# A change to a kernel

A Trainium2 kernel in Tile for eight cores. Each change is traced through the code before it is run; then its result is given, and at the end why.

## The inputs

From the reference program:

~~~python
kernel_name = 'mk_flamingo_gated_d1_seqx_r4_5e74d6'
~~~

The reference program's inputs, by name, type and shape, before any split over the cores:

~~~text
x: bfloat16 [4, 512, 512]
ctx_2048: bfloat16 [4, 512, 512]
g_xattn: bfloat16 [1]
g_ffn: bfloat16 [1]
L0_xattn_w: bfloat16 [512]
L0_xattn_u: bfloat16 [512]
L0_ffn_ln1_w: bfloat16 [512]
L0_ffn_ln2_w: bfloat16 [512]
L0_ffn_Wq: bfloat16 [512, 512]
L0_ffn_Wk: bfloat16 [512, 512]
L0_ffn_Wv: bfloat16 [512, 512]
L0_ffn_Wo: bfloat16 [512, 512]
L0_ffn_A: bfloat16 [512, 16]
L0_ffn_B: bfloat16 [16, 2048]
L0_ffn_W_in_base: bfloat16 [2048, 512]
L0_ffn_W_up_base: bfloat16 [2048, 512]
L0_ffn_W_down: bfloat16 [512, 2048]
~~~

## The kernel

This version passes the check below. Lines that stand in the diff are not repeated here, as marked.

~~~python
import math
from contextlib import ExitStack
import concourse.bass as bass
import concourse.tile as tile
from concourse import mybir
from concourse.libnrt import (
    PhysicalAddress,
    get_dma_mask_from_physical,
    logical_to_physical_core_id,
)
from concourse.masks import make_identity
BF = mybir.dt.bfloat16
F32 = mybir.dt.float32
ACTF = mybir.ActivationFunctionType
ALU = mybir.AluOpType
AX = mybir.AxisListType
POOL = mybir.EngineType.Pool
PAIR_AXES = ("core_a", "core_b")
# ... lines 19 to 38 stand in the diff
    return logical_to_physical_core_id(base + rank, arm.node_id_4, trn_type="TRN2")
def _send(tc, cc, plan, after=None):
    for arm in tc.SwitchCoreId([POOL]):
        me = arm.logical % 8
# ... lines 43 to 52 stand in the diff
            pa = PhysicalAddress.from_phys(dst_phys)
            transfers.append(
                bass.RemoteDMATransfer(
                    dma_engine_mask=mask,
                    srcs=[src],
                    dsts=[bass.Dst(dst, rid=pa.rid, pnc=pa.pnc, write_sem=sem.sem)],
                    alu_op=bass.HOSTGEN_ALU_COPY,
                )
            )
        if transfers:
            cc.remote_dma_fused(transfers)
        if after is not None:
            after(me)
def kernel(tc, ins, outs):
    nc = tc.nc
    out = outs[0]
    V, S, G, T = nc.vector, nc.scalar, nc.gpsimd, nc.tensor
    with ExitStack() as es:
        big = es.enter_context(tc.sbuf_pool(name="big", bufs=1))
        wk = es.enter_context(tc.sbuf_pool(name="wk", bufs=2))
        ps = es.enter_context(tc.psum_pool(name="ps", bufs=2))
# ... lines 74 to 116 stand in the diff
        ident = bt([128, 128], BF, "ident")
        G.memset(ident[:], 0.0)
        G.affine_select(out=ident[:], in_=ident[:], pattern=[[-1, 128]], compare_op=ALU.not_equal,
                        fill=1.0, base=0, channel_multiplier=1)
        epsb = bt([128, 1], F32, "epsb")
# ... lines 122 to 189 stand in the diff
            V.bn_stats(st[:, t], x_sb[:, t])
            V.bn_aggr(mv[:, t], st[:, t])
# ... lines 192 to 236 stand in the diff
                for j in range(4):
# ... lines 238 to 264 stand in the diff
            return wk.tile([128, 512], F32, name=name, tag="f32", bufs=12)
        def w_scan(ct):
            o = o_t[ct]
            V.tensor_tensor_scan(o[:, 1:513], vt[:, ct:ct + 1].to_broadcast([128, 512]), kT[:, ct], NEG, ALU.add, ALU.max)
            g = f32t("g")
            V.scalar_tensor_tensor(g[:], o[:, 0:512], vt[:, ct:ct + 1], kT[:, ct], ALU.add, ALU.subtract)
            W[ct]["g"] = g
        def w_a2(ct):
            d = W[ct]
            m2, m1 = f32t("m2"), f32t("m1")
            V.tensor_scalar(m2[:], d["g"][:], 0.0, None, ALU.max)
            V.tensor_scalar(m1[:], d["g"][:], 0.0, None, ALU.min)
            d["e2"], d["a2"] = f32t("e2"), f32t("a2_")
            S.activation(d["e2"][:], m2[:], ACTF.Exp, scale=-1.0)
            S.activation(d["a2"][:], m1[:], ACTF.Exp)
            d["ev2"] = f32t("ev2")
            G.tensor_tensor(d["ev2"][:], d["e2"][:], vT[:, ct], ALU.mult)
# ... lines 282 to 302 stand in the diff
            d["rd"] = f32t("rd")
            S.activation(d["rd"][:], ln[:], ACTF.Exp, scale=-1.0)
# ... lines 305 to 313 stand in the diff
            y = wk.tile([128, 512], BF, name="y")
            V.tensor_tensor(y[:], d["dn"][:, 1], d["rd"][:], ALU.mult)
            V.tensor_tensor(x1o[:, ct], y[:], xT[:, ct], ALU.add)
        def w_send(ct):
            sem = (sem_x0, sem_x1)[ct]
            def plan(me):
# ... lines 320 to 373 stand in the diff
        lv = f32t("lv")
        S.activation(lv[:], var[:], ACTF.Ln)
        sc = f32t("sc")
        S.activation(sc[:], lv[:], ACTF.Exp, scale=-0.5)
        scb = bt([128, 512], BF, "scb")
        S.activation(scb[:], lv[:], ACTF.Exp, scale=-0.5)
        xc = [bt([128, 2, 512], BF, f"xc{i}") for i in range(2)]
        xh_t = [bt([128, 2, 512], BF, f"xh{i}") for i in range(2)]
        def xh(dk):
            return xh_t[dk % 2][:, dk // 2]
        for ct in range(2):
            V.tensor_tensor(xc[ct][:], x1r[ct][:], mu[:].unsqueeze(1).to_broadcast([128, 2, 512]), ALU.subtract)
        qT = [bt([128, 512], BF, f"qT{g}") for g in range(2)]
        kTt = [bt([128, 512], BF, f"kT{g}") for g in range(2)]
        V.tensor_tensor(qT[0][:], qk0[:, 0], sc[:], ALU.mult)
        V.tensor_tensor(kTt[0][:], qk0[:, 1], sc[:], ALU.mult)
        for ct in range(2):
            V.tensor_tensor(xh_t[ct][:], xc[ct][:], scb[:].unsqueeze(1).to_broadcast([128, 2, 512]), ALU.mult)
        lr = f32t("lr")
# ... lines 393 to 399 stand in the diff
        zo = bt([128, 4, 256], BF, "zo")
        ST_OFF = {0: 0, 1: 512, 3: 896, 2: 1024}
        pTs = [None] * 4
        mxs = [None] * 4
# ... lines 404 to 413 stand in the diff
                    r = slice(32 * j, 32 * j + 32)
                    T.matmul(p[:, a, c0:c0 + n], lhsT=qT[g][r, qt * 128:(qt + 1) * 128], rhs=kTt[g][r, 0:n],
                             start=(c0 == 0), stop=False)
# ... lines 417 to 423 stand in the diff
                V.tensor_reduce(mm[hg][:, qt, col:col + 33:32], p[:, :, c0:c0 + n], axis=AX.X, op=ALU.max, negate=True)
        def max_t(hg):
            g, js = heads(hg)
            r = slice(32 * js[0], 32 * js[0] + 64)
            p = px([128, 512], BF, "mp")
            for qt in range(4):
                T.transpose(p[:, qt * 128:(qt + 1) * 128], mm[hg][:, qt], ident[:])
# ... lines 431 to 441 stand in the diff
                tot += n
                for a, j in enumerate(js):
                    r = slice(32 * j, 32 * j + 32)
                    T.matmul(p[:, a, c0:c0 + n], lhsT=kTt[g][r, kt * 128:(kt + 1) * 128], rhs=qT[g][r, kt * 128:512],
                             start=(c0 == 0), stop=False)
                for a, j in enumerate(js):
                    r = slice(32 * j, 32 * j + 32)
                    T.matmul(p[:, a, c0:c0 + n], lhsT=sel[r, :], rhs=mxs[hg][r, kt * 128:512],
                             start=False, stop=False)
# ... lines 451 to 458 stand in the diff
            g, js = heads(hg)
            pT = pTs[hg]
            p = px([128, 2, 4, 17], F32, "pvp")
            for a, j in enumerate(js):
                h = 4 * g + j
                for qt in range(4):
                    for kt in range(qt + 1):
                        c0 = ST_OFF[kt] + (qt - kt) * 128
                        T.matmul(p[:, a, qt], lhsT=pT[:, a, c0:c0 + 128], rhs=vaug[:, kt, h], start=(kt == 0), stop=(kt == qt))
            return p
        def pv_norm(hg, p):
            rl = wk.tile([128, 2, 4], F32, name="rl")
            V.reciprocal(rl[:], p[:, :, :, 16])
            att = wk.tile([128, 2, 4, 16], F32, name="att")
            V.tensor_tensor(att[:], p[:, :, :, 0:16], rl[:].unsqueeze(3).to_broadcast([128, 2, 4, 16]), ALU.mult)
            t = acc[hg % 2]
            if hg == 0:
                V.tensor_tensor(t[:], att[:, 0], att[:, 1], ALU.add)
            else:
# ... lines 478 to 506 stand in the diff
            for hh in range(2):
                zz = wk.tile([128, 512], BF, name="zz")
# ... lines 509 to 557 stand in the diff
            b, h = me // 2, me % 2
            return [(2 * b + e, at_r[:, h], at_s[:], sem_at, 8) for e in range(2)]
# ... lines 560 to 575 stand in the diff
        V.tensor_copy(mod[:, :, :, 0:16], mod1[:].unsqueeze(2).to_broadcast([128, 4, 4, 16]))
        p = px([128, 512], BF, "pmt")
        for t in range(4):
# ... lines 579 to 610 stand in the diff
        def send_part(i):
            S.activation(part[i][:], dps[i][:], ACTF.Copy)
            sem = (sem_p0, sem_p1)[i]
            def plan(me):
                return [(me ^ 1, pr[i][:], part[i][:], sem, 8)]
            _send(tc, cc, plan)
            cc.wait_inc(sem, 8, acquire=[pr[i][:]])
# ... lines 618 to 648 stand in the diff
~~~

## The check

Each version is built for the chip and then run in the instruction-level simulator with its race detector on. The run must end, and the outputs must be finite and agree with the reference within bounds. A version can fail by a data race, a semaphore race, a deadlock, NaN or inf, wrong values, a read of memory that it has not written, or a refusal by the build. The simulator fills memory that was never written with NaN and refuses most reads of bytes that still belong to an earlier tile. Tile gives a tile its slot at its first write; tiles of one tag take their slots in the order in which the code first writes them, while other ready work may be reordered; a deadlock over slots is found when the kernel is built.

## Change 1, to the kernel above

~~~diff
--- before.py
+++ after.py
@@ -19,20 +19,22 @@
 NEG = -1e38
 LN_EPS = 1e-5
 RMS_EPS = 1e-6
+SLICE_AXES = ("hbm", "core_a", "core_b")
 def input_shard_spec():
     return {
         "x": (PAIR_AXES, None, None),
         "ctx_2048": (PAIR_AXES, None, "hbm"),
         "L0_xattn_w": ("hbm",),
         "L0_xattn_u": ("hbm",),
-        "L0_ffn_Wq": ("hbm", None),
-        "L0_ffn_Wk": ("hbm", None),
-        "L0_ffn_Wv": ("hbm", None),
+        "L0_ffn_ln1_w": (PAIR_AXES,),
+        "L0_ffn_Wq": ("hbm", PAIR_AXES),
+        "L0_ffn_Wk": ("hbm", PAIR_AXES),
+        "L0_ffn_Wv": ("hbm", PAIR_AXES),
         "L0_ffn_Wo": (None, "hbm"),
-        "L0_ffn_B": (None, "hbm"),
-        "L0_ffn_W_in_base": ("hbm", None),
-        "L0_ffn_W_up_base": ("hbm", None),
-        "L0_ffn_W_down": (None, "hbm"),
+        "L0_ffn_B": (None, SLICE_AXES),
+        "L0_ffn_W_in_base": (SLICE_AXES, None),
+        "L0_ffn_W_up_base": (SLICE_AXES, None),
+        "L0_ffn_W_down": (None, SLICE_AXES),
     }
 def _phys(arm, rank):
     base = arm.logical - arm.logical % 8
@@ -43,10 +45,16 @@
         src_phys = _phys(arm, me)
         taken = 0
         transfers = []
+        todo = []
         for dst_rank, dst, src, sem, count in plan(me):
             dst_phys = _phys(arm, dst_rank)
-            free = get_dma_mask_from_physical(src_phys, dst_phys) & ~taken
-            pick = [e for e in range(16) if free >> e & 1][:count]
+            todo.append((get_dma_mask_from_physical(src_phys, dst_phys), dst_phys, dst, src, sem, count))
+        narrow = 0xFFFF
+        for t in todo:
+            narrow &= t[0]
+        for allowed, dst_phys, dst, src, sem, count in sorted(todo, key=lambda t: bin(t[0]).count("1")):
+            free = [e for e in range(16) if (allowed & ~taken) >> e & 1]
+            pick = sorted(free, key=lambda e: (narrow >> e & 1, e))[:count]
             assert len(pick) == count
             mask = sum(1 << e for e in pick)
             taken |= mask
@@ -74,43 +82,50 @@
         es.enter_context(tc.manual_schedule())
         def bt(shape, dt, name):
             return big.tile(shape, dt, name=name, tag=name)
-        def pa(shape, dt, name):
-            return ps.tile(shape, dt, name=name, tag="A", bufs=3)
+        def pS(shape, dt, name):
+            return ps.tile(shape, dt, name=name, tag="S", bufs=1)
+        def pT_(shape, dt, name):
+            return ps.tile(shape, dt, name=name, tag="T", bufs=1)
+        def pF(shape, dt, name):
+            return ps.tile(shape, dt, name=name, tag="F", bufs=2)
         def px(shape, dt, name):
             return ps.tile(shape, dt, name=name, tag="x", bufs=2)
+        S.preload_act_table_set("exp_and_others")
         x_sb = bt([128, 4, 512], BF, "x_sb")
         xo_sb = bt([128, 4, 256], BF, "xo_sb")
         c_sb = bt([128, 4, 256], BF, "c_sb")
-        vec = bt([12, 128], BF, "vec")
+        vec = bt([9, 128], BF, "vec")
         gx = bt([128, 2], BF, "gx")
         wo_n = bt([128, 4, 256], BF, "wo_n")
         a_n = bt([128, 4, 16], BF, "a_n")
-        wq_n = bt([128, 2, 512], BF, "wq_n")
-        wk_n = bt([128, 2, 512], BF, "wk_n")
-        wv_n = bt([128, 2, 512], BF, "wv_n")
-        win_n = bt([128, 8, 512], BF, "win_n")
-        wup_n = bt([128, 8, 512], BF, "wup_n")
-        wd_n = bt([128, 4, 1024], BF, "wd_n")
-        b4 = bt([128, 1024], BF, "b4")
+        wq_n = bt([128, 2, 128], BF, "wq_n")
+        wk_n = bt([128, 2, 128], BF, "wk_n")
+        wv_n = bt([128, 2, 128], BF, "wv_n")
+        win_n = bt([128, 2, 512], BF, "win_n")
+        wup_n = bt([128, 2, 512], BF, "wup_n")
+        wd_n = bt([128, 4, 256], BF, "wd_n")
         xr = ins["x"][0].rearrange("(t p) c -> p t c", p=128)
         for t in range(4):
             nc.sync.dma_start(out=x_sb[:, t], in_=xr[:, t])
+        nc.scalar.dma_start(out=c_sb[:], in_=ins["ctx_2048"][0].rearrange("(t p) c -> p t c", p=128))
         nc.scalar.dma_start(out=gx[:, 0:1], in_=ins["g_xattn"][:].unsqueeze(0).to_broadcast([128, 1]))
-        nc.scalar.dma_start(out=gx[:, 1:2], in_=ins["g_ffn"][:].unsqueeze(0).to_broadcast([128, 1]))
-        nc.scalar.dma_start(out=c_sb[:], in_=ins["ctx_2048"][0].rearrange("(t p) c -> p t c", p=128))
+        nc.scalar.dma_start(out=vec[0:2], in_=ins["L0_xattn_w"].rearrange("(t p) -> t p", p=128))
+        nc.scalar.dma_start(out=vec[2:4], in_=ins["L0_xattn_u"].rearrange("(t p) -> t p", p=128))
         pid = nc.sync.partition_id()
         half = nc.sync.snap(pid % 2)
         hoff = nc.sync.snap(half * 256)
         nc.sync.dma_start(out=xo_sb[:], in_=xr[:, :, bass.ds(hoff, 256)])
-        nc.scalar.dma_start(out=vec[0:2], in_=ins["L0_xattn_w"].rearrange("(t p) -> t p", p=128))
-        nc.scalar.dma_start(out=vec[2:4], in_=ins["L0_xattn_u"].rearrange("(t p) -> t p", p=128))
-        nc.scalar.dma_start(out=vec[4:8], in_=ins["L0_ffn_ln1_w"].rearrange("(t p) -> t p", p=128))
-        nc.scalar.dma_start(out=vec[8:12], in_=ins["L0_ffn_ln2_w"].rearrange("(t p) -> t p", p=128))
         nc.sync.dma_start(out=wq_n[:], in_=ins["L0_ffn_Wq"].rearrange("(t p) f -> p t f", p=128))
         nc.sync.dma_start(out=wk_n[:], in_=ins["L0_ffn_Wk"].rearrange("(t p) f -> p t f", p=128))
+        nc.sync.dma_start(out=vec[4:5], in_=ins["L0_ffn_ln1_w"].rearrange("(t p) -> t p", p=128))
+        nc.sync.dma_start(out=vec[5:9], in_=ins["L0_ffn_ln2_w"].rearrange("(t p) -> t p", p=128))
+        nc.sync.dma_start(out=gx[:, 1:2], in_=ins["g_ffn"][:].unsqueeze(0).to_broadcast([128, 1]))
         nc.sync.dma_start(out=a_n[:], in_=ins["L0_ffn_A"].rearrange("(t p) f -> p t f", p=128))
         nc.sync.dma_start(out=wo_n[:], in_=ins["L0_ffn_Wo"].rearrange("(t p) f -> p t f", p=128))
         nc.sync.dma_start(out=wv_n[:], in_=ins["L0_ffn_Wv"].rearrange("(t p) f -> p t f", p=128))
+        nc.sync.dma_start(out=wup_n[:], in_=ins["L0_ffn_W_up_base"].rearrange("(t p) f -> p t f", p=128))
+        nc.sync.dma_start(out=win_n[:], in_=ins["L0_ffn_W_in_base"].rearrange("(t p) f -> p t f", p=128))
+        nc.sync.dma_start(out=wd_n[:], in_=ins["L0_ffn_W_down"].rearrange("(t p) f -> p t f", p=128))
         dpid = nc.vector.partition_id()
         dhalf = nc.vector.snap(dpid % 2)
         offs_half = [nc.vector.snap((1 - dhalf) * 256), nc.vector.snap(dhalf * 256)]
@@ -122,68 +137,70 @@
         V.memset(epsb[:], LN_EPS)
         ones = bt([128, 128], BF, "ones")
         V.memset(ones[:], 1.0 / 512.0)
+        o_t = [bt([128, 516], F32, f"o{i}") for i in range(2)]
+        pq_t = [bt([128, 2, 514], BF, f"pq{i}") for i in range(2)]
+        for i in range(2):
+            V.memset(o_t[i][:, 0:1], NEG)
+            V.memset(pq_t[i][:, :, 0:1], 0.0)
         hm = bt([128, 4], F32, "hm")
         G.memset(hm[:], 1.0)
         G.affine_select(out=hm[:], in_=hm[:], pattern=[[-32, 4]], compare_op=ALU.is_ge,
                         fill=0.0, base=0, channel_multiplier=1)
         G.affine_select(out=hm[:], in_=hm[:], pattern=[[32, 4]], compare_op=ALU.is_ge,
                         fill=0.0, base=31, channel_multiplier=-1)
-        o_t = [bt([128, 516], F32, f"o{i}") for i in range(2)]
-        pq_t = [bt([128, 2, 514], BF, f"pq{i}") for i in range(2)]
-        for i in range(2):
-            V.memset(o_t[i][:, 0:1], NEG)
-            V.memset(pq_t[i][:, :, 0:1], 0.0)
-        mm = [bt([128, 4, 128], BF, f"mm{g}") for g in range(4)]
-        for g in range(4):
-            V.memset(mm[g][:].bitcast(F32), 0.0)
-        sel = bt([128, 128], BF, "sel")
-        V.memset(sel[:], 0.0)
-        for j in range(4):
-            V.memset(sel[32 * j:32 * j + 1], 1.0)
-        vaug = bt([128, 4, 8, 17], BF, "vaug")
-        V.memset(vaug[:, :, :, 16:17], 1.0)
-        b_4 = b4
-        V.memset(b_4[:].bitcast(F32), 0.0)
+        wB = bt([128, 4, 2304], BF, "wB")
+        wC = bt([128, 4, 2, 512], BF, "wC")
+        wA = bt([128, 4, 656], BF, "wA")
+        wAo = bt([128, 640], BF, "wAo")
+        G.memset(wB[:, 0, 2048:2304].bitcast(F32), 0.0)
+        for i in range(4):
+            nc.sync.dma_start(out=wB[32 * i:32 * i + 16, 0, 2048:2304], in_=ins["L0_ffn_B"][:, :])
         x1r = [bt([128, 2, 512], BF, f"x1r{i}") for i in range(2)]
         at_r = bt([128, 2, 64], F32, "at_r")
         pr = [bt([128, 512], BF, f"pr{i}") for i in range(2)]
         fin = [bt([128, 8, 512], BF, f"fin{i}") for i in range(2)]
-        for i in range(2):
-            G.memset(fin[i][:].bitcast(F32), 0.0)
-        mq = bt([128, 128], BF, "mq")
-        G.memset(mq[:], 0.0)
-        G.affine_select(out=mq[:], in_=mq[:], pattern=[[-1, 128]], compare_op=ALU.is_ge,
-                        fill=-1e30, base=0, channel_multiplier=1)
-        mk = bt([128, 128], BF, "mk")
-        G.memset(mk[:], 0.0)
-        G.affine_select(out=mk[:], in_=mk[:], pattern=[[1, 128]], compare_op=ALU.is_ge,
-                        fill=-1e30, base=0, channel_multiplier=-1)
-        for i in range(4):
-            nc.sync.dma_start(out=b4[32 * i:32 * i + 16, :], in_=ins["L0_ffn_B"][:, :])
-        nc.sync.dma_start(out=wup_n[:], in_=ins["L0_ffn_W_up_base"].rearrange("(t p) f -> p t f", p=128))
-        nc.sync.dma_start(out=win_n[:], in_=ins["L0_ffn_W_in_base"].rearrange("(t p) f -> p t f", p=128))
-        nc.sync.dma_start(out=wd_n[:], in_=ins["L0_ffn_W_down"].rearrange("(t p) f -> p t f", p=128))
         cc = es.enter_context(
             tc.collective(
                 replica_groups=[list(range(8))],
-                shared_outs=[x1r[0][:], x1r[1][:], at_r[:], pr[0][:], pr[1][:], fin[0][:], fin[1][:]],
-                sems=7,
+                shared_outs=[wA[:], wB[:], wC[:], x1r[0][:], x1r[1][:], at_r[:], pr[0][:], pr[1][:],
+                             fin[0][:], fin[1][:]],
+                sems=10,
             )
         )
-        sem_x0, sem_x1, sem_at, sem_p0, sem_p1, sem_f0, sem_f1 = cc.sems
+        sem_a, sem_b, sem_c, sem_x0, sem_x1, sem_at, sem_p0, sem_p1, sem_f0, sem_f1 = cc.sems
+        mm = [bt([128, 4, 128], BF, f"mm{g}") for g in range(4)]
+        sel = bt([128, 128], BF, "sel")
+        vaug = bt([128, 4, 8, 17], BF, "vaug")
+        mod = bt([128, 4, 4, 32], BF, "mod")
+        mq = bt([128, 128], BF, "mq")
+        mk = bt([128, 128], BF, "mk")
+        def consts1():
+            G.memset(mq[:], 0.0)
+            G.affine_select(out=mq[:], in_=mq[:], pattern=[[-1, 128]], compare_op=ALU.is_ge,
+                            fill=-1e30, base=0, channel_multiplier=1)
+            G.memset(mk[:], 0.0)
+            G.affine_select(out=mk[:], in_=mk[:], pattern=[[1, 128]], compare_op=ALU.is_ge,
+                            fill=-1e30, base=0, channel_multiplier=-1)
+            G.memset(sel[:], 0.0)
+            for j in range(4):
+                G.memset(sel[32 * j:32 * j + 1], 1.0)
+            G.memset(vaug[:, :, :, 16:17], 1.0)
+            for g in range(4):
+                G.memset(mm[g][:].bitcast(F32), 0.0)
+            G.memset(mod[:].bitcast(F32), 0.0)
         tg = bt([128, 2], F32, "tg")
         S.activation(tg[:], gx[:], ACTF.Tanh)
         S.preload_act_table_set("natural_log_exp_and_others")
-        def tr_to(src, name, alloc):
-            p = alloc([128, 2, 512], BF, name)
-            for ct in range(2):
+        def tr_to(src, name, alloc, cts=(0, 1), p=None):
+            if p is None:
+                p = alloc([128, 2, 512], BF, name)
+            for ct in cts:
                 for t in range(4):
                     T.transpose(p[:, ct, t * 128:(t + 1) * 128], src[:, t, ct * 128:(ct + 1) * 128], ident[:])
             return p
         vT = bt([128, 2, 512], BF, "vT")
         xT = bt([128, 2, 512], BF, "xT")
         pc = tr_to(c_sb, "pc", px)
-        S.activation(vT[:], pc[:], ACTF.Copy, scale=tg[:, 0:1])
         st = bt([128, 4, 6], F32, "st")
         mv = bt([128, 4, 2], F32, "mv")
         for t in range(4):
@@ -192,45 +209,32 @@
         r1 = bt([128, 4], F32, "r1")
         S.activation(r1[:], mv[:, :, 1], ACTF.Ln, bias=epsb[:])
         S.activation(r1[:], r1[:], ACTF.Exp, scale=-0.5)
+        S.activation(vT[:], pc[:], ACTF.Copy, scale=tg[:, 0:1])
         vps = px([128, 16], BF, "vps")
-        T.transpose(vps[:, 0:12], vec[:], ident[0:12, 0:12])
-        vt = bt([128, 12], F32, "vt")
-        V.tensor_copy(vt[:], vps[:, 0:12])
+        T.transpose(vps[:, 0:9], vec[:], ident[0:9, 0:9])
+        ktok = bt([128, 4, 256], BF, "ktok")
+        for ct in range(2):
+            for t in range(4):
+                cs = slice(128 * ct, 128 * ct + 128)
+                V.tensor_scalar(ktok[:, t, cs], xo_sb[:, t, cs], mv[:, t, 0:1], r1[:, t:t + 1], ALU.subtract, ALU.mult)
+            if ct == 0:
+                vt = bt([128, 9], F32, "vt")
+                V.tensor_copy(vt[:], vps[:, 0:9])
+        kT = tr_to(ktok, "pk", pF, (0,))
+        tr_to(ktok, "pk", pF, (1,), kT)
+        cpos = bt([128, 2], F32, "cpos")
         cneg = bt([128, 2], F32, "cneg")
-        V.scalar_tensor_tensor(cneg[:], vt[:, 0:2], -1.0, vt[:, 2:4], ALU.mult, ALU.subtract)
-        l1s = bt([128, 4], F32, "l1s")
-        V.tensor_scalar(l1s[:], vt[:, 4:8], 32.0 ** -0.25, None, ALU.mult)
-        ktok = bt([128, 4, 256], BF, "ktok")
-        for t in range(4):
-            V.tensor_scalar(ktok[:, t], xo_sb[:, t], mv[:, t, 0:1], r1[:, t:t + 1], ALU.subtract, ALU.mult)
-        kT = tr_to(ktok, "pk", pa)
+        l1s = bt([128, 1], F32, "l1s")
         pxx = tr_to(xo_sb, "pxx", px)
         S.activation(xT[:], pxx[:], ACTF.Copy)
-        winT = bt([128, 4, 1024], BF, "winT")
-        wupT = bt([128, 4, 1024], BF, "wupT")
-        wdT = bt([128, 8, 512], BF, "wdT")
-        wqk = bt([128, 4, 512], BF, "wqk")
-        wvp = bt([128, 4, 144], BF, "wvp")
         mbd = bt([128, 2, 4, 16], BF, "mbd")
-        def prep_qk(i):
-            p = px([128, 2, 512], BF, "pw1")
-            for n in range(2):
-                dk = 2 * i + n
-                for t in range(2):
-                    T.transpose(p[:, n, t * 128:(t + 1) * 128], wq_n[:, t, dk * 128:(dk + 1) * 128], ident[:])
-                    T.transpose(p[:, n, 256 + t * 128:256 + (t + 1) * 128], wk_n[:, t, dk * 128:(dk + 1) * 128], ident[:])
-            for n in range(2):
-                dk = 2 * i + n
-                S.activation(wqk[:, dk], p[:, n], ACTF.Copy, scale=l1s[:, dk:dk + 1])
-        cm = bt([128, 512], BF, "cm")
-        def prep_center():
-            p = px([128, 512], F32, "pcm")
-            for dk in range(4):
-                T.matmul(p[:], lhsT=ones[:], rhs=wqk[:, dk], start=(dk == 0), stop=(dk == 3))
-            S.activation(cm[:], p[:], ACTF.Copy)
-        def prep_center2(dks):
-            for dk in dks:
-                G.tensor_tensor(wqk[:, dk], wqk[:, dk], cm[:], ALU.subtract)
+        cmn = bt([128, 512], BF, "cmn")
+        def prep_qk():
+            p = px([128, 512], BF, "pw1")
+            for t in range(2):
+                T.transpose(p[:, t * 128:(t + 1) * 128], wq_n[:, t], ident[:])
+                T.transpose(p[:, 256 + t * 128:256 + (t + 1) * 128], wk_n[:, t], ident[:])
+            S.activation(wAo[:, 0:512], p[:], ACTF.Copy, scale=l1s[:])
         def prep_v1():
             p = px([128, 2, 16], F32, "pm")
             for i in range(2):
@@ -238,27 +242,42 @@
                     T.matmul(p[:, i], lhsT=wo_n[:, j, i * 128:(i + 1) * 128], rhs=a_n[:, j], start=(j == 0), stop=(j == 3))
             V.tensor_tensor(mbd[:], p[:].unsqueeze(2).to_broadcast([128, 2, 4, 16]),
                             hm[:].unsqueeze(1).unsqueeze(3).to_broadcast([128, 2, 4, 16]), ALU.mult)
-            V.tensor_tensor(wvp[:, :, 128:144], a_n[:], vt[:, 8:12].unsqueeze(2).to_broadcast([128, 4, 16]), ALU.mult)
         def prep_v2():
-            p = px([128, 4, 128], F32, "pv_")
-            for dk in range(4):
-                for i in range(2):
-                    T.matmul(p[:, dk, i * 64:(i + 1) * 64], lhsT=wv_n[:, i, dk * 128:(dk + 1) * 128],
-                             rhs=mbd[:, i].rearrange("p a b -> p (a b)"), start=True, stop=True)
-            for dk in range(4):
-                S.activation(wvp[:, dk, 0:128], p[:, dk], ACTF.Copy, scale=vt[:, 4 + dk:5 + dk])
-        def prep_ffn(src, dst, dk):
-            p = px([128, 8, 128], BF, "pw2")
-            for t in range(8):
-                T.transpose(p[:, t], src[:, t, dk * 128:(dk + 1) * 128], ident[:])
-            S.activation(dst[:, dk], p[:].rearrange("p a b -> p (a b)"), ACTF.Copy, scale=vt[:, 8 + dk:9 + dk])
-        def prep_wd(f4):
-            p = pa([128, 4, 512], BF, "pw3")
-            for j in range(4):
+            p = px([128, 128], F32, "pv_")
+            for i in range(2):
+                T.matmul(p[:, i * 64:(i + 1) * 64], lhsT=wv_n[:, i], rhs=mbd[:, i].rearrange("p a b -> p (a b)"),
+                         start=True, stop=True)
+            S.activation(wAo[:, 512:640], p[:], ACTF.Copy, scale=vt[:, 4:5])
+        def prep_in(i):
+            p = px([128, 2, 512], BF, "pw2")
+            for n in range(2):
+                dk = 2 * i + n
+                for t in range(2):
+                    T.transpose(p[:, n, t * 128:(t + 1) * 128], wup_n[:, t, dk * 128:(dk + 1) * 128], ident[:])
+                    T.transpose(p[:, n, 256 + t * 128:256 + (t + 1) * 128], win_n[:, t, dk * 128:(dk + 1) * 128], ident[:])
+            for n in range(2):
+                dk = 2 * i + n
+                S.activation(wB[:, 0, dk * 512:(dk + 1) * 512], p[:, n], ACTF.Copy, scale=vt[:, 5 + dk:6 + dk])
+        def prep_wd():
+            p = px([128, 2, 512], BF, "pw3")
+            for j in range(2):
                 for dk in range(4):
-                    ft = 4 * f4 + j
-                    T.transpose(p[:, j, dk * 128:(dk + 1) * 128], wd_n[:, dk, ft * 128:(ft + 1) * 128], ident[:])
-            S.activation(wdT[:, 4 * f4:4 * f4 + 4], p[:], ACTF.Copy, scale=tg[:, 1:2])
+                    T.transpose(p[:, j, dk * 128:(dk + 1) * 128], wd_n[:, dk, j * 128:(j + 1) * 128], ident[:])
+            S.activation(wC[:, 0], p[:], ACTF.Copy, scale=tg[:, 1:2])
+        def send_wA():
+            def plan(me):
+                b, h = me // 2, me % 2
+                return [(2 * c + h, wA[:, b, 0:640], wAo[:], sem_a, 4) for c in range(4)]
+            _send(tc, cc, plan)
+        def send_w(tile, sem):
+            def plan(me):
+                b, h = me // 2, me % 2
+                return [(2 * (b ^ s) + h, tile[:, s], tile[:, 0], sem, 8 if s == 1 else 4) for s in range(1, 4)]
+            _send(tc, cc, plan)
+        def warm(n):
+            p = px([128, 512], F32, "warm")
+            for _ in range(n):
+                T.matmul(p[:], lhsT=ident[:], rhs=vT[:, 0], start=True, stop=True)
         x1o = bt([128, 2, 512], BF, "x1o")
         W = [dict() for _ in range(2)]
         def f32t(name):
@@ -282,21 +301,26 @@
         def w_ae(ct):
             d = W[ct]
             mE, mA = f32t("mE"), f32t("mA")
-            V.tensor_scalar(mE[:], d["g"][:], cneg[:, ct:ct + 1], 0.0, ALU.add, ALU.max)
-            V.tensor_scalar(mA[:], d["g"][:], cneg[:, ct:ct + 1], 0.0, ALU.add, ALU.min)
+            S.activation(mE[:], d["g"][:], ACTF.Relu, bias=cneg[:, ct:ct + 1])
             d["e"] = wk.tile([128, 512], BF, name="e")
             d["a"] = wk.tile([128, 512], BF, name="a")
             S.activation(d["e"][:], mE[:], ACTF.Exp, scale=-1.0)
-            S.activation(d["a"][:], mA[:], ACTF.Exp)
+            S.activation(mA[:], d["g"][:], ACTF.Relu, scale=-1.0, bias=cpos[:, ct:ct + 1])
+            S.activation(d["a"][:], mA[:], ACTF.Exp, scale=-1.0)
             d["ev"] = wk.tile([128, 512], BF, name="ev")
             G.tensor_tensor(d["ev"][:], d["e"][:], vT[:, ct], ALU.mult)
+            d["dn"] = (pS, pT_)[ct]([128, 2, 512], F32, "dn")
+            T.matmul(d["dn"][:, 0], lhsT=ident[:], rhs=d["e"][:], start=True, stop=False)
+        def w_ae2(ct):
+            d = W[ct]
+            T.matmul(d["dn"][:, 1], lhsT=ident[:], rhs=d["ev"][:], start=True, stop=False)
         def w_q(ct):
             d = W[ct]
             V.tensor_tensor_scan(pq_t[ct][:, 1, 1:513], d["a2"][:], d["e2"][:], 0.0, ALU.mult, ALU.add)
+        def w_q2(ct):
+            d = W[ct]
             d["aq"] = wk.tile([128, 512], BF, name="aq")
             V.tensor_tensor(d["aq"][:], pq_t[ct][:, 1, 0:512], d["a"][:], ALU.mult)
-            d["dn"] = pa([128, 2, 512], F32, "dn")
-            T.matmul(d["dn"][:, 0], lhsT=ident[:], rhs=d["e"][:], start=True, stop=False)
             T.matmul(d["dn"][:, 0], lhsT=ident[:], rhs=d["aq"][:], start=False, stop=True)
             ln = f32t("ln")
             S.activation(ln[:], d["dn"][:, 0], ACTF.Ln)
@@ -305,9 +329,10 @@
         def w_p(ct):
             d = W[ct]
             V.tensor_tensor_scan(pq_t[ct][:, 0, 1:513], d["a2"][:], d["ev2"][:], 0.0, ALU.mult, ALU.add)
+        def w_p2(ct):
+            d = W[ct]
             d["ap"] = wk.tile([128, 512], BF, name="ap")
             V.tensor_tensor(d["ap"][:], pq_t[ct][:, 0, 0:512], d["a"][:], ALU.mult)
-            T.matmul(d["dn"][:, 1], lhsT=ident[:], rhs=d["ev"][:], start=True, stop=False)
             T.matmul(d["dn"][:, 1], lhsT=ident[:], rhs=d["ap"][:], start=False, stop=True)
         def w_y(ct):
             d = W[ct]
@@ -320,54 +345,77 @@
                 b, h = me // 2, me % 2
                 return [(2 * b + e, x1r[ct][:, h], x1o[:, ct], sem, 8) for e in range(2)]
             _send(tc, cc, plan)
-            cc.wait_inc(sem, 16, acquire=[x1r[ct][:]])
         w_scan(0)
+        prep_qk()
+        V.scalar_tensor_tensor(cneg[:], vt[:, 0:2], -1.0, vt[:, 2:4], ALU.mult, ALU.subtract)
+        V.tensor_tensor(cpos[:], vt[:, 0:2], vt[:, 2:4], ALU.add)
+        V.tensor_scalar(l1s[:], vt[:, 4:5], 32.0 ** -0.25, None, ALU.mult)
         w_a2(0)
+        prep_v1()
+        w_scan(1)
         w_ae(0)
-        prep_qk(0)
-        w_scan(1)
+        prep_v2()
+        send_wA()
         w_q(0)
         w_a2(1)
-        prep_qk(1)
+        prep_in(0)
+        w_q2(0)
+        w_ae2(0)
         w_p(0)
         w_ae(1)
-        prep_center()
+        prep_in(1)
+        send_w(wB, sem_b)
+        w_p2(0)
+        w_q(1)
         w_y(0)
         w_send(0)
-        prep_v1()
-        w_q(1)
-        prep_center2(range(4))
-        prep_v2()
+        w_q2(1)
+        w_ae2(1)
+        prep_wd()
         w_p(1)
-        prep_ffn(wup_n, wupT, 0)
+        send_w(wC, sem_c)
+        cc.wait_inc(sem_a, 16, acquire=[wA[:]])
+        pcm = px([128, 512], F32, "pcm")
+        for dk in range(4):
+            T.matmul(pcm[:], lhsT=ones[:], rhs=wA[:, dk, 0:512], start=(dk == 0), stop=(dk == 3))
+        S.activation(cmn[:], pcm[:], ACTF.Copy, scale=-4.0)
+        w_p2(1)
         w_y(1)
+        consts1()
+        cc.wait_inc(sem_x0, 16, acquire=[x1r[0][:]])
         w_send(1)
-        for dk in range(1, 4):
-            prep_ffn(wup_n, wupT, dk)
+        G.tensor_tensor(wA[:, :, 640:656], a_n[:], vt[:, 5:9].unsqueeze(2).to_broadcast([128, 4, 16]), ALU.mult)
+        cc.wait_inc(sem_x1, 16, acquire=[x1r[1][:]])
+        cc.wait_inc(sem_b, 16, acquire=[wB[:]])
+        cc.wait_inc(sem_c, 16, acquire=[wC[:]])
         order = [0, 2, 1, 3]
         def x1(dk):
             return x1r[dk % 2][:, dk // 2]
         sq = [bt([128, 2, 512], BF, f"sq{i}") for i in range(2)]
-        me_p = pa([128, 2, 512], F32, "me_p")
-        qk0 = pa([128, 2, 512], F32, "qk0")
-        qk1 = [px([128, 512], F32, f"qk1{i}") for i in range(2)]
+        me_p = pS([128, 2, 512], F32, "me_p")
+        qk0 = pT_([128, 2, 512], F32, "qk0")
+        qk1 = [pF([128, 512], F32, f"qk1{i}") for i in range(2)]
+        qk_dst = ((0, qk0[:, 0]), (256, qk0[:, 1]), (128, qk1[0][:]), (384, qk1[1][:]))
+        mu = bt([128, 512], BF, "mu")
+        musq = f32t("musq")
         for ct in range(2):
             V.tensor_tensor(sq[ct][:], x1r[ct][:], x1r[ct][:], ALU.mult)
             for hh in range(2):
-                first, last = ct == 0 and hh == 0, ct == 1 and hh == 1
-                T.matmul(me_p[:, 0], lhsT=ones[:], rhs=x1r[ct][:, hh], start=first, stop=last)
-            for hh in range(2):
-                first, last = ct == 0 and hh == 0, ct == 1 and hh == 1
-                T.matmul(me_p[:, 1], lhsT=ones[:], rhs=sq[ct][:, hh], start=first, stop=last)
-            for c0, dst in ((0, qk0[:, 0]), (256, qk0[:, 1]), (128, qk1[0][:]), (384, qk1[1][:])):
+                T.matmul(me_p[:, 0], lhsT=ones[:], rhs=x1r[ct][:, hh], start=ct == 0 and hh == 0, stop=ct == 1 and hh == 1)
+            for n, (c0, dst) in enumerate(qk_dst):
                 for hh in range(2):
-                    first, last = ct == 0 and hh == 0, ct == 1 and hh == 1
                     dk = 2 * hh + ct
-                    T.matmul(dst, lhsT=wqk[:, dk, c0:c0 + 128], rhs=x1(dk), start=first, stop=last)
-        mu = bt([128, 512], BF, "mu")
-        musq = f32t("musq")
+                    T.matmul(dst, lhsT=wA[:, dk, c0:c0 + 128], rhs=x1(dk), start=ct == 0 and hh == 0, stop=False)
+                if n == 0:
+                    for hh in range(2):
+                        T.matmul(me_p[:, 1], lhsT=ones[:], rhs=sq[ct][:, hh], start=ct == 0 and hh == 0,
+                                 stop=ct == 1 and hh == 1)
+            if ct == 0:
+                warm(8)
+        S.activation(mu[:], me_p[:, 0], ACTF.Copy)
         S.activation(musq[:], me_p[:, 0], ACTF.Square, scale=math.sqrt(1.0 + RMS_EPS))
-        S.activation(mu[:], me_p[:, 0], ACTF.Copy)
+        for c0, dst in qk_dst:
+            T.matmul(dst, lhsT=cmn[:, c0:c0 + 128], rhs=mu[:], start=False, stop=True)
         var = f32t("var")
         V.scalar_tensor_tensor(var[:], me_p[:, 1], 1.0 + RMS_EPS, musq[:], ALU.mult, ALU.subtract)
         V.tensor_scalar(var[:], var[:], 0.0, LN_EPS * RMS_EPS, ALU.max, ALU.add)
@@ -393,7 +441,7 @@
         S.activation(lr[:], var[:], ACTF.Ln, bias=epsb[:], scale=1.0 / (1.0 + RMS_EPS))
         rs = bt([128, 512], BF, "rs")
         S.activation(rs[:], lr[:], ACTF.Exp, scale=-0.5)
-        up = big.tile([128, 8, 512], BF, name="up", tag="wup_n")
+        up = big.tile([128, 8, 512], BF, name="up")
         gb = big.tile([128, 8, 512], BF, name="gb")
         hA = bt([128, 4, 16], F32, "hA")
         z = big.tile([128, 4, 512], BF, name="z", tag="x_sb")
@@ -404,10 +452,10 @@
         def heads(hg):
             g, jj = hg // 2, hg % 2
             return g, [2 * jj, 2 * jj + 1]
-        def s_chunk(hg, c):
+        def s_chunk(hg, c, alloc=pS):
             g, js = heads(hg)
             parts = (((3, 0),), ((2, 0), (0, 384)), ((1, 0),))[c]
-            p = pa([128, 2, 512], F32, "sp")
+            p = alloc([128, 2, 512], F32, "sp")
             for qt, c0 in parts:
                 n = (qt + 1) * 128
                 for a, j in enumerate(js):
@@ -417,7 +465,8 @@
             for qt, c0 in parts:
                 n = (qt + 1) * 128
                 for a in range(2):
-                    T.matmul(p[:, a, c0 + n - 128:c0 + n], lhsT=ident[:], rhs=mq[:], start=False, stop=(qt, c0) == parts[-1])
+                    T.matmul(p[:, a, c0 + n - 128:c0 + n], lhsT=ident[:], rhs=mq[:], start=False,
+                             stop=(qt, c0) == parts[-1])
             for qt, c0 in parts:
                 n = (qt + 1) * 128
                 col = 32 * js[0]
@@ -431,11 +480,11 @@
             mxs[hg] = wk.tile([128, 512], BF, name="mx")
             S.activation(mxs[hg][r], p[r], ACTF.Copy)
             pTs[hg] = wk.tile([128, 2, 1280], BF, name="pT")
-        def st_chunk(hg, c):
+        def st_chunk(hg, c, alloc=pT_):
             g, js = heads(hg)
             parts = (((0, 0),), ((1, 0), (3, 384)), ((2, 0),))[c]
             base = (0, 512, 1024)[c]
-            p = pa([128, 2, 512], F32, "stp")
+            p = alloc([128, 2, 512], F32, "stp")
             tot = 0
             for kt, c0 in parts:
                 n = 512 - 128 * kt
@@ -451,8 +500,7 @@
             for kt, c0 in parts:
                 for a in range(2):
                     T.matmul(p[:, a, c0:c0 + 128], lhsT=ident[:], rhs=mk[:], start=False, stop=(kt, c0) == parts[-1])
-            pT = pTs[hg]
-            S.activation(pT[:, :, base:base + tot], p[:, :, 0:tot], ACTF.Exp)
+            S.activation(pTs[hg][:, :, base:base + tot], p[:, :, 0:tot], ACTF.Exp)
         acc = [bt([128, 4, 16], F32, f"acc{i}") for i in range(2)]
         at_s = bt([128, 64], F32, "at_s")
         def pv_mm(hg):
@@ -478,29 +526,36 @@
                 V.tensor_tensor(t[:], att[:, 0], acc[(hg - 1) % 2][:], ALU.add)
                 dst = at_s[:].rearrange("p (t r) -> p t r", r=16) if hg == 3 else t[:]
                 V.tensor_tensor(dst, t[:], att[:, 1], ALU.add)
-        def ffn_in(wT, dst, i, eng):
-            p = pa([128, 2, 512], F32, "pf")
-            for n in range(2):
-                ft = 2 * i + n
-                for m, dk in enumerate(order):
-                    T.matmul(p[:, n], lhsT=wT[:, dk, ft * 128:(ft + 1) * 128], rhs=xh(dk), start=(m == 0), stop=(m == 3))
+        def ffn_in(which, dst, ft, eng):
+            p = pF([128, 512], F32, "pf")
+            s, n = ft // 2, ft % 2
+            for m, dk in enumerate(order):
+                c0 = dk * 512 + which * 256 + n * 128
+                T.matmul(p[:], lhsT=wB[:, s, c0:c0 + 128], rhs=xh(dk), start=(m == 0), stop=(m == 3))
             if eng is S:
-                S.activation(dst[:, 2 * i:2 * i + 2], p[:], ACTF.Copy)
+                S.activation(dst[:, ft], p[:], ACTF.Copy)
             else:
-                V.tensor_copy(dst[:, 2 * i:2 * i + 2], p[:])
+                V.tensor_copy(dst[:, ft], p[:])
+        def U(ft, eng):
+            ffn_in(0, up, ft, eng)
+        def GB(ft, eng):
+            ffn_in(1, gb, ft, eng)
         def v_part(i):
             p = px([128, 2, 144], F32, "pvv")
             for n in range(2):
                 t = 2 * i + n
                 for m, dk in enumerate(order):
-                    T.matmul(p[:, n], lhsT=xh(dk)[:, t * 128:(t + 1) * 128], rhs=wvp[:, dk], start=(m == 0), stop=(m == 3))
-            V.tensor_copy(vaug[:, 2 * i:2 * i + 2, :, 0:16], p[:, :, 0:128].rearrange("p t (h r) -> p t h r", r=16))
-            V.tensor_copy(hA[:, 2 * i:2 * i + 2], p[:, :, 128:144])
+                    T.matmul(p[:, n], lhsT=xh(dk)[:, t * 128:(t + 1) * 128], rhs=wA[:, dk, 512:656], start=(m == 0), stop=(m == 3))
+            S.activation(vaug[:, 2 * i:2 * i + 2, :, 0:16], p[:, :, 0:128].rearrange("p t (h r) -> p t h r", r=16), ACTF.Copy)
+            S.activation(hA[:, 2 * i:2 * i + 2], p[:, :, 128:144], ACTF.Copy)
         s_chunk(0, 0)
-        s_chunk(0, 1)
-        prep_ffn_late = [(win_n, winT, dk) for dk in range(4)]
+        v_part(0)
+        v_part(1)
         V.tensor_tensor(qT[1][:], qk1[0][:], sc[:], ALU.mult)
         V.tensor_tensor(kTt[1][:], qk1[1][:], sc[:], ALU.mult)
+        s_chunk(0, 1, pT_)
+        U(0, S)
+        s_chunk(0, 2)
         rsg = bt([128, 512], BF, "rsg")
         V.tensor_scalar(rsg[:], rs[:], tg[:, 1:2], None, ALU.mult)
         for ct in range(2):
@@ -509,49 +564,50 @@
                 G.tensor_tensor(zz[:], xc[ct][:, hh], rsg[:], ALU.mult)
                 G.tensor_tensor(z[:, 2 * hh + ct], zz[:], x1r[ct][:, hh], ALU.add)
         nc.sync.dma_start(out=zo[:], in_=z[:, :, bass.ds(hoff, 256)])
-        s_chunk(0, 2)
-        v_part(0)
-        v_part(1)
-        ffn_in(wupT, up, 0, S)
-        s_chunk(1, 0)
+        U(1, S)
+        s_chunk(1, 0, pT_)
+        U(2, S)
         max_t(0)
-        prep_ffn(win_n, winT, 0)
+        s_chunk(1, 1)
         st_chunk(0, 0)
-        s_chunk(1, 1)
+        U(3, V)
+        s_chunk(1, 2)
         st_chunk(0, 1)
-        s_chunk(1, 2)
-        ffn_in(wupT, up, 1, S)
-        st_chunk(0, 2)
+        U(4, S)
         s_chunk(2, 0)
         max_t(1)
+        st_chunk(0, 2)
+        U(5, V)
+        s_chunk(2, 1)
+        st_chunk(1, 0)
         p0 = pv_mm(0)
-        st_chunk(1, 0)
+        U(6, S)
+        s_chunk(2, 2)
         pv_norm(0, p0)
-        s_chunk(2, 1)
         st_chunk(1, 1)
-        ffn_in(wupT, up, 2, S)
-        s_chunk(2, 2)
+        U(7, V)
+        s_chunk(3, 0)
+        max_t(2)
         st_chunk(1, 2)
-        s_chunk(3, 0)
-        prep_ffn(win_n, winT, 1)
-        max_t(2)
+        GB(0, S)
+        s_chunk(3, 1)
+        st_chunk(2, 0)
         p1 = pv_mm(1)
-        st_chunk(2, 0)
+        GB(1, V)
+        s_chunk(3, 2)
         pv_norm(1, p1)
-        s_chunk(3, 1)
         st_chunk(2, 1)
-        ffn_in(wupT, up, 3, S)
-        s_chunk(3, 2)
-        st_chunk(2, 2)
-        prep_ffn(win_n, winT, 2)
+        GB(2, S)
         max_t(3)
+        st_chunk(2, 2, pS)
+        GB(3, V)
+        st_chunk(3, 0)
         p2 = pv_mm(2)
-        st_chunk(3, 0)
+        st_chunk(3, 1, pS)
         pv_norm(2, p2)
-        st_chunk(3, 1)
-        prep_ffn(win_n, winT, 3)
+        GB(4, V)
         st_chunk(3, 2)
-        ffn_in(winT, gb, 0, V)
+        GB(5, V)
         p3 = pv_mm(3)
         pv_norm(3, p3)
         def plan_at(me):
@@ -560,16 +616,12 @@
         _send(tc, cc, plan_at)
         cc.wait_inc(sem_at, 16, acquire=[at_r[:]])
         S.preload_act_table_set("silu_and_others")
-        ffn_in(winT, gb, 1, S)
-        ffn_in(winT, gb, 2, V)
-        ffn_in(winT, gb, 3, S)
-        prep_wd(0)
-        prep_wd(1)
+        GB(6, S)
+        GB(7, V)
+        warm(6)
         asum = bt([128, 64], F32, "asum")
         V.tensor_tensor(asum[:], at_r[:, 0], at_r[:, 1], ALU.add)
         S.activation(asum[:], asum[:], ACTF.Tanh)
-        mod = bt([128, 4, 4, 32], BF, "mod")
-        V.memset(mod[:].bitcast(F32), 0.0)
         mod1 = bt([128, 4, 16], BF, "mod1")
         V.scalar_tensor_tensor(mod1[:].rearrange("p t r -> p (t r)"), asum[:], 0.1,
                                hA[:].rearrange("p t r -> p (t r)"), ALU.mult, ALU.mult)
@@ -579,32 +631,31 @@
             T.transpose(p[:, t * 128:(t + 1) * 128], mod[:, t].rearrange("p a b -> p (a b)"), ident[:])
         mT = bt([128, 512], BF, "mT")
         V.tensor_copy(mT[:], p[:])
-        gu = big.tile([128, 8, 512], BF, name="gu", tag="win_n")
-        def gate(i):
-            p = pa([128, 2, 512], F32, "pg")
+        gu = bt([128, 8, 512], BF, "gu")
+        def gate(i, alloc):
+            p = alloc([128, 2, 512], F32, "pg")
             for n in range(2):
                 T.matmul(p[:, n], lhsT=ident[:], rhs=gb[:, 2 * i + n], start=True, stop=False)
             for n in range(2):
-                ft = 2 * i + n
-                r = slice(32 * (ft % 4), 32 * (ft % 4) + 32)
-                T.matmul(p[:, n], lhsT=b4[r, ft * 128:(ft + 1) * 128], rhs=mT[r, :], start=False, stop=True)
-            sg = wk.tile([128, 2, 512], BF, name="sg", tag="f32", bufs=12)
+                r = slice(64 * (i % 2) + 32 * n, 64 * (i % 2) + 32 * n + 32)
+                T.matmul(p[:, n], lhsT=wB[r, i, 2048 + n * 128:2048 + (n + 1) * 128], rhs=mT[r, :], start=False, stop=True)
+            sg = wk.tile([128, 2, 512], BF, name="sg")
             S.activation(sg[:], p[:], ACTF.Silu)
             for hh in range(2):
                 V.tensor_tensor(gu[:, 2 * i:2 * i + 2, bass.ds(offs_half[hh], 256)], sg[:, :, 256 * hh:256 * hh + 256],
                                 up[:, 2 * i:2 * i + 2, 256 * hh:256 * hh + 256], ALU.mult)
         dps = {}
         def down(slot, fts):
+            own = slot >= 2
             if slot not in dps:
-                dps[slot] = px([128, 512], F32, "po")
-            own = slot >= 2
+                dps[slot] = (pF if slot % 2 else px)([128, 512], F32, "po")
+                if own:
+                    for dk in range(4):
+                        T.matmul(dps[slot][:, dk * 128:(dk + 1) * 128], lhsT=zo[:, dk, (slot - 2) * 128:(slot - 1) * 128],
+                                 rhs=ident[:], start=(dk == 0), stop=False)
             p = dps[slot]
-            if own and fts[0] == 0:
-                for dk in range(4):
-                    T.matmul(p[:, dk * 128:(dk + 1) * 128], lhsT=zo[:, dk, (slot - 2) * 128:(slot - 1) * 128],
-                             rhs=ident[:], start=(dk == 0), stop=False)
             for ft in fts:
-                T.matmul(p[:], lhsT=gu[:, ft, slot * 128:(slot + 1) * 128], rhs=wdT[:, ft],
+                T.matmul(p[:], lhsT=gu[:, ft, slot * 128:(slot + 1) * 128], rhs=wC[:, ft // 2, ft % 2],
                          start=(not own and ft == 0), stop=(ft == 7))
         part = [bt([128, 512], BF, f"part{i}") for i in range(2)]
         fo = [bt([128, 512], BF, f"fo{i}") for i in range(2)]
@@ -618,31 +669,36 @@
         def send_fin(i):
             V.tensor_tensor(fo[i][:], dps[2 + i][:], pr[i][:], ALU.add)
             def plan(me):
-                return [(0, fin[i][:, me], fo[i][:], (sem_f0, sem_f1)[i], 8)]
+                return [(0, fin[i][:, me], fo[i][:], (sem_f0, sem_f1)[i], 8)] if me else []
             _send(tc, cc, plan)
         def wait_fin(i):
             def after(me):
                 if me == 0:
-                    cc.wait_inc((sem_f0, sem_f1)[i], 64, acquire=[fin[i][:]])
+                    cc.wait_inc((sem_f0, sem_f1)[i], 56, acquire=[fin[i][:]])
             _send(tc, cc, lambda me: [], after)
-        gate(0)
-        gate(1)
+        orr = out[:, :, :].flatten().rearrange("(r t p f) -> p r t f", r=8, t=2, p=128)
+        def store(i):
+            with tc.If(pid == 0):
+                nc.sync.dma_start(out=orr[:, 0, i], in_=fo[i][:])
+                nc.sync.dma_start(out=orr[:, 1:8, i], in_=fin[i][:, 1:8])
+        gate(0, pS)
+        gate(1, pT_)
         down(0, [0, 1])
-        gate(2)
+        gate(2, pS)
         down(0, [2, 3])
-        gate(3)
-        down(0, [4, 5, 6, 7])
+        down(2, [0, 1])
+        gate(3, pT_)
+        down(2, [2, 3])
+        down(0, [4, 5])
+        down(0, [6, 7])
         send_part(0)
-        down(2, list(range(8)))
+        down(2, [4, 5, 6, 7])
         send_fin(0)
         down(1, list(range(8)))
         send_part(1)
+        wait_fin(0)
         down(3, list(range(8)))
         send_fin(1)
-        wait_fin(0)
-        orr = out[:, :, :].flatten().rearrange("(r t p f) -> p r t f", r=8, t=2, p=128)
-        for k in range(2):
-            (nc.sync if k else nc.scalar).dma_start(out=orr[:, 4 * k:4 * k + 4, 0], in_=fin[0][:, 4 * k:4 * k + 4])
+        store(0)
         wait_fin(1)
-        for k in range(2):
-            (nc.sync if k else nc.scalar).dma_start(out=orr[:, 4 * k:4 * k + 4, 1], in_=fin[1][:, 4 * k:4 * k + 4])
+        store(1)
~~~

### Trace

1. Hunks in order.
   - Spec: `SLICE_AXES`; Wq/Wk/Wv, `ln1_w`, B, W_in, W_up and W_down are cut further.
   - `_send`: picks engines scarcest first.
   - PSUM tags: A becomes S(1), T(1) and F(2); x stays at 2.
   - Loads: smaller weight tiles, `vec` of 9 rows.
   - Shared buffers `wA`, `wB`, `wC`, ten semaphores, and `consts1` on GpSimd.
   - Prep: `kT` in F; `cpos`, `cneg` and `l1s` allocated; new `prep_qk`, `prep_v1/2`, `prep_in`, `prep_wd`, `send_wA`, `send_w`, `warm`.
   - `w_*` split up, with Relu on ScalarE.
   - New issue sequence, and centring through `cmn`.
   - Attention and FFN interleave over S/T/F; `gate`, `down`, `fin` and `store`.

2. PSUM total. `dn`, `me_p`, `qk0`, `sp`, `stp` and `pg` are [128,2,512] F32 = 4 KiB = 2 banks. S takes 2 and T takes 2. F holds [128,512] F32 or [128,2,512] BF, one bank each, so 2. x tiles are at most 2 KiB, so 2. The sum is 8 of 8 banks, which fits.

3. SBUF. Per partition, removed: `winT`, `wupT`, `wdT` 24 KiB, `wqk` 4 KiB, `wvp` 1152 B, `b4` 2 KiB, 18 KiB from the three FFN tiles and 4.5 KiB from Wq/Wk/Wv. Added: `wB` 18432, `wC` 8192, `wA` 5248, `wAo` 1280, own slots for `up` and `gu` 16384, `sg` 4096. About 53.6 KiB leaves and 52.4 KiB arrives, so there is no growth.

4. Semaphore counts. `send_wA`: the four cores of equal `h` each send 4, and `cc.wait_inc(sem_a, 16, ...)` matches. `send_w`: s=1 brings 8, s=2 and s=3 bring 4 each, sum 16, matching `sem_b` and `sem_c`. `fin`: `if me else []` leaves seven senders of 8 = 56, the new constant.

5. Slot meaning in `wB`. Core b receives the slice of `b ^ s` in slot s. `U`, `GB`, `gate` (`wB[r, i, 2048...]`) and `down` (`wC[:, ft // 2, ft % 2]`) all use the same slot for a given ft, so the permuted order only reorders a sum. `prep_in` puts up at dk*512+0..255 and in at +256..511; `c0 = dk * 512 + which * 256 + n * 128` reads them back the same way.

6. Does the late centring give the same numbers? `pcm` holds the column mean w̄ on every partition; `cmn` = -4·w̄. The matmul over 128 partitions gives -512·w̄·mu, which is the sum the old subtraction removed. The algebra agrees.

7. Relu rewrite. `cneg` = -w-u and `cpos` = w+u. `relu(-g+cpos)` is -min(g+cneg, 0), and the Exp has `scale=-1.0`. Equal to the old `mA`.

8. New small operands: who writes `cneg`, `cpos` and `l1s` before their first read? All three are only allocated in the prep part: `l1s = bt([128, 1], F32, "l1s")`; the old write `V.tensor_scalar(l1s[:], vt[:, 4:8], ...)` beside it is removed. The new issue text reads:
   `w_scan(0)`
   `prep_qk()`
   `V.scalar_tensor_tensor(cneg[:], ...)`
   `V.tensor_tensor(cpos[:], ...)`
   `V.tensor_scalar(l1s[:], vt[:, 4:5], 32.0 ** -0.25, None, ALU.mult)`.
   `cneg` and `cpos` are first read in `w_ae(0)`, later in this text, so they close.

9. For `l1s` the reader is inside `prep_qk`: `S.activation(wAo[:, 0:512], p[:], ACTF.Copy, scale=l1s[:])`. `prep_qk()` is an ordinary Python call that issues at once, two source lines after `w_scan(0)` begins and three VectorE instructions before the write. Could a dependency turn it round? Tile derives dependencies from accesses already traced; at the ScalarE read no write of `l1s` has been traced, so no read-after-write edge exists. The later VectorE write is seen as a write after a read and is held behind the ScalarE instruction.

10. Could those bytes hold something valid? The tag is `l1s`, used by that one `bt` call, in a pool with one buffer, so no earlier tile of that tag supplied values. The tile has no slot at all before its first write, and the only write comes after. The scale pointer is thus memory never written (NaN in the simulator), on every core and every schedule. If the read were let through, `wAo[:, 0:512]` would be NaN, go out by `send_wA`, and reach `pcm`, `qk0` and the output.

11. Other reads before writes. `vt` is written in the ktok loop at ct 0, before `w_scan(0)`. `mbd` comes from `prep_v1` before `prep_v2`. `hm` is written early by GpSimd. `wA[:, :, 640:656]` is written after the `sem_a` wait and before `v_part`. `mm`, `sel`, `mq` and `mk` are filled in `consts1` before attention, and so is the last column of `vaug`; `v_part` writes its other columns before `pv_mm`. `fin[:, 0]` loses its memset, but `store` reads only `fin[i][:, 1:8]`, and row 0 comes from `fo`.

12. Slots in attention. `mxs[2]` takes over the slot of `mxs[0]` after `st_chunk(0, 2)`; `pTs[3]` is first written in `st_chunk(3, 0)`, after `pv_mm(1)`. Of the f32 tag's 12 slots, `a2_` of ct 1, the 13th tile, needs one to be free again, and `g` of ct 0 has its last read in `w_ae(0)`, already issued; for `mE` of ct 1, `a2_` of ct 0 has its last read in `w_p(0)`, issued just before `w_ae(1)`. No cycle shows.

13. Weighing. Non-zero cores no longer store `out`; the lines that say which cores are compared are not printed, and this is only a possibility met at the end. The read of `l1s` in `prep_qk` comes first and is certain on every schedule. The forecast is a refused read of memory that was never written; a stop at build time or a NaN are the lesser forms of the same fault.

Verdict before the run: it reads memory that it has not written, or goes out of bounds (chance of passing: 4 in 100).

### Result

The version read memory that it had not written, or went out of bounds.

~~~text
concourse.bass_interp.WorkerFailure: Worker process crashed during simulation: 1 (exit code 1), 2 (exit code 1), 3 (exit code 1), 4 (exit code 1), 5 (exit code 1), 6 (exit code 1), 7 (exit code 1), 8 (exit code 1)
Worker 1 raised RuntimeError: Attempt to read data for sbuf tensor l1s_244 (id: 57) accessed memory that's uninitialized
(The other workers' errors are in this exception's `raised`, and on stderr.)
~~~

## Trying a fix

Steps 8 to 10 found it: `l1s_244` (id 57), named by worker 1, is the `l1s` that `prep_qk()` reads as its scale before its only write. Moving the call below that write, where `cneg` and `cpos` are also ready, supplies the missing order.

~~~diff
--- before.py
+++ after.py
@@ -347,8 +347,8 @@
             _send(tc, cc, plan)
         w_scan(0)
-        prep_qk()
         V.scalar_tensor_tensor(cneg[:], vt[:, 0:2], -1.0, vt[:, 2:4], ALU.mult, ALU.subtract)
         V.tensor_tensor(cpos[:], vt[:, 0:2], vt[:, 2:4], ALU.add)
         V.tensor_scalar(l1s[:], vt[:, 4:5], 32.0 ** -0.25, None, ALU.mult)
+        prep_qk()
         w_a2(0)
         prep_v1()
~~~

The scale read now follows a traced write, so it waits for it; `vt` is written earlier, in the `ktok` loop. No tile, slot or count changes, and the order of the `x` tiles stays the same. What weighs against a pass is what the early stop hid: the remote sends, the late centring, and `out`, which cores other than zero no longer store. The counts of 16 and 56 and the slot orders recount cleanly, so a pass is likelier than not. Chance of passing: 80 in 100.

The patched version passed the check.

The pass confirms that the early call was the only fault this check met in the version. The patch cures it: the scale read now waits for a real write. It adds no order beyond that, except that ScalarE can no longer start the Wq and Wk copy before `l1s` is ready, which was never valid. Nothing of the change is given up, and no other printed small operand needs mending. The patched version was not run on a chip.

## Why change 1 failed

A read is served only by a write traced before it; a write traced later is instead held behind the read. The rule comes from how Tile records dependencies as the code issues its instructions. Before the change the write of `l1s` stood in the preparation part, well ahead of `prep_qk(0)`, and that order was the protection.

On a chip the same program order would scale the Wq/Wk slices by whatever bytes lay there, and `send_wA` would pass them to four cores. The code settles that harm; not run.

The trace in hindsight. The forecast was right, and steps 8 to 10 decided it.

Step 9 is false in its counts. It says "two source lines after `w_scan(0)` begins"; `prep_qk()` is the very next line. It says "three VectorE instructions before the write"; the write is itself the third, so two (`cneg`, `cpos`) stand between. The order claimed is unaffected.

Step 13's doubt that non-zero cores no longer store `out` is settled: the patched version has the same `store` and passed, so the check accepts it.

To carry over. When a change moves a helper call or a small operand's computation, find for each scale or bias the helper reads the line that writes it, and confirm that line is issued before the call, since Tile does not turn a later write into the source of an earlier read.
